# A change to a kernel

A Trainium2 kernel in Tile. Each change is traced through the code before it is run; then its result is given, and at the end why.

## The inputs

From the reference program:

~~~python
kernel_name = 'mk_sandwich_d1_jaxref_r4_0ae248'
_drawn_inputs = setup_inputs
def setup_inputs(seed: int=0):
    np.random.seed(seed)
    _w = jnp.asarray
    def _L0_attn_setup():
        import jax, jax.numpy as jnp
        import numpy as np
        B, S, D = (4, 512, 256)
        H, K = (16, 64)
        EPS = 0.001
        key = jax.random.key(seed)
        ks = jax.random.split(key, 11)
        s = 0.02
        return {'x': jax.random.normal(ks[0], (B, S, D), jnp.float32), 'Wq': jax.random.normal(ks[1], (D, H, K), jnp.float32) * s, 'bq': jnp.zeros((H, K), jnp.float32), 'Wk': jax.random.normal(ks[2], (D, H, K), jnp.float32) * s, 'bk': jnp.zeros((H, K), jnp.float32), 'Wv': jax.random.normal(ks[3], (D, H, K), jnp.float32) * s, 'bv': jnp.zeros((H, K), jnp.float32), 'Wo': jax.random.normal(ks[4], (H, K, D), jnp.float32) * s, 'bo': jnp.zeros((D,), jnp.float32), 'gamma': jnp.ones((D,), jnp.float32), 'beta': jnp.zeros((D,), jnp.float32)}
    _L0_attn_in = _L0_attn_setup()
    def _L0_ffn_setup():
        import jax, jax.numpy as jnp
        import numpy as np
        DIM = 256
        HIDDEN = 768
        SCALE = 1.0 / 127.0
        def _dequant(w_int, dtype):
            return w_int.astype(dtype) * jnp.asarray(SCALE, dtype)
        key = jax.random.key(seed)
        k_x, k_g, k_u, k_d = jax.random.split(key, 4)
        x = jax.random.normal(k_x, (4, 512, DIM), dtype=jnp.float32)
        w_gate = jax.random.randint(k_g, (HIDDEN, DIM), -127, 128, dtype=jnp.int32)
        w_up = jax.random.randint(k_u, (HIDDEN, DIM), -127, 128, dtype=jnp.int32)
        w_down = jax.random.randint(k_d, (DIM, HIDDEN), -127, 128, dtype=jnp.int32)
        return {'x': x, 'w_gate': w_gate, 'w_up': w_up, 'w_down': w_down}
    _L0_ffn_in = _L0_ffn_setup()
    _d = {'L0_attn_x': _L0_attn_in['x'], 'L0_attn_Wq': _L0_attn_in['Wq'], 'L0_attn_bq': _L0_attn_in['bq'], 'L0_attn_Wk': _L0_attn_in['Wk'], 'L0_attn_bk': _L0_attn_in['bk'], 'L0_attn_Wv': _L0_attn_in['Wv'], 'L0_attn_bv': _L0_attn_in['bv'], 'L0_attn_Wo': _L0_attn_in['Wo'], 'L0_attn_bo': _L0_attn_in['bo'], 'L0_attn_gamma': _L0_attn_in['gamma'], 'L0_attn_beta': _L0_attn_in['beta'], 'L0_ffn_w_gate': _L0_ffn_in['w_gate'], 'L0_ffn_w_up': _L0_ffn_in['w_up'], 'L0_ffn_w_down': _L0_ffn_in['w_down']}
    _x0 = _d['L0_attn_x']
    _d['L0_attn_x'] = jax.random.normal(jax.random.fold_in(jax.random.key(seed), 1), (2, 2048, 256), dtype=_x0.dtype)
    del _x0
    return _d
def setup_inputs(seed=0):
    import zlib
    import numpy as np
    out = dict(_drawn_inputs(seed))
    spreads = {'L0_attn_bq': (0.0, 0.8),
     'L0_attn_bk': (0.0, 2.0),
     'L0_attn_bv': (0.0, 0.349),
     'L0_attn_bo': (0.0, 0.1),
     'L0_attn_gamma': (1.0, 0.2),
     'L0_attn_beta': (0.0, 0.1)}
    factors = {'L0_attn_Wq': 8.0, 'L0_attn_Wk': 8.0, 'L0_attn_Wv': 8.0}
    for name, (base, spread) in spreads.items():
        noise = np.random.default_rng([zlib.crc32(name.encode()), seed]).standard_normal(out[name].shape)
        drawn = base * np.exp(spread * noise) if base else spread * noise
        out[name] = jnp.asarray(drawn.astype(out[name].dtype))
    for name, factor in factors.items():
        out[name] = (out[name] * factor).astype(out[name].dtype)
    return out
~~~

## The kernel

This version passes the check below.

~~~python
from contextlib import ExitStack
import concourse.bass as bass
import concourse.tile as tile
from concourse import mybir
from concourse.masks import make_identity
from concourse._compat import with_exitstack
F32 = mybir.dt.float32
F32R = mybir.dt.float32r
I32 = mybir.dt.int32
AF = mybir.ActivationFunctionType
ALU = mybir.AluOpType
AX = mybir.AxisListType
PSUM = bass.MemoryType.PSUM
P = 128
LN_EPS = 1e-5
ATTN_EPS = 1e-3
WSCALE = 1.0 / 127.0
@with_exitstack
def kernel_body(
    ctx: ExitStack,
    tc: tile.TileContext,
    x: bass.AP,
    Wq: bass.AP,
    bq: bass.AP,
    Wk: bass.AP,
    bk: bass.AP,
    Wv: bass.AP,
    bv: bass.AP,
    Wo: bass.AP,
    bo: bass.AP,
    gamma: bass.AP,
    beta: bass.AP,
    w_gate: bass.AP,
    w_up: bass.AP,
    w_down: bass.AP,
    out: bass.AP,
):
    nc = tc.nc
    B, S, D = x.shape
    H, K = Wq.shape[1:]
    HID = w_gate.shape[0]
    DC = D // P
    NT = S // P
    NP = H // 2
    QB = 512
    NQ = S // QB
    QT = QB // P
    HC = HID // P
    TB = 512
    TT = TB // P
    NC = S // TB
    QSCALE = float(K) ** -0.5
    assert K == 64 and DC == 2 and NT == 16 and NQ == 4 and NP % 2 == 0
    const = ctx.enter_context(tc.tile_pool(name="const", bufs=1))
    st = ctx.enter_context(tc.tile_pool(name="st", bufs=3))
    dram = ctx.enter_context(tc.tile_pool(name="dram", bufs=1, space=bass.MemoryType.DRAM))
    ident = const.tile([P, P], F32, name="ident")
    make_identity(nc, ident)
    ones = const.tile([P, K], F32, name="ones")
    nc.vector.memset(ones, 1.0)
    attn_dram = dram.tile([B, NC, P, TT, D], F32, name="attn_dram")
    x1_dram = dram.tile([B, NC, P, TT, D], F32, name="x1_dram")
    xT_dram = dram.tile([B, NC, P, 2, DC, TB], F32, name="xT_dram")
    wg_dram = dram.tile([P, 2, DC, HID], F32, name="wg_dram")
    wu_dram = dram.tile([P, 2, DC, HID], F32, name="wu_dram")
    wd_dram = dram.tile([P, 2, HC, D], F32, name="wd_dram")
    mvx = [const.tile([P, NT, 2], F32, name=f"mvx{b}") for b in range(B)]
    rsx = [const.tile([P, NT], F32, name=f"rsx{b}") for b in range(B)]
    def f32(t):
        return t.bitcast(F32)
    def ln_stats(src_tiles, mv, t0):
        for i, s in enumerate(src_tiles):
            bs = st.tile([P, 6], F32, tag="bs", name="bs")
            nc.vector.bn_stats(out=bs, in_=s)
            nc.vector.bn_aggr(out=mv[:, t0 + i, :], in_=bs)
    def ln_rstd(rs, var, n, eps):
        v = st.tile([P, n], F32, tag=f"nv{n}", name="nv")
        nc.vector.tensor_scalar(v, var, eps, None, ALU.add)
        g = st.tile([P, n], I32, tag=f"ng{n}", name="ng")
        nc.vector.tensor_scalar(g, v.bitcast(I32), -0.5, 1597463007.0, ALU.mult, ALU.add)
        h = st.tile([P, n], F32, tag=f"nh{n}", name="nh")
        nc.vector.tensor_scalar(h, v, -0.5, None, ALU.mult)
        y = g.bitcast(F32)
        for i in range(4):
            t = st.tile([P, n], F32, tag=f"nt{n}", name="nt")
            nc.vector.tensor_tensor(t, h, y, ALU.mult)
            t2 = st.tile([P, n], F32, tag=f"nu{n}", name="nu")
            nc.vector.tensor_tensor(t2, t, y, ALU.mult)
            d = rs if i == 3 else st.tile([P, n], F32, tag=f"ny{n}", name="ny")
            nc.vector.scalar_tensor_tensor(d, t2, 1.5, y, ALU.add, ALU.mult)
            y = d
    def ln_apply(dst, src, mean, rstd):
        nc.vector.tensor_scalar(dst, src, mean, rstd, ALU.subtract, ALU.mult)
    def x_like(ap, b, c):
        return ap[b, c * TB : (c + 1) * TB, :].rearrange("(t p) d -> p t d", p=P)
    def x_chunk(b, c):
        return x_like(x, b, c)
    def rows(ap, n):
        return ap.unsqueeze(1).to_broadcast([P, n, D])
    aw = ctx.enter_context(tc.tile_pool(name="aw", bufs=1))
    kp = ctx.enter_context(tc.tile_pool(name="kp", bufs=6))
    op = ctx.enter_context(tc.tile_pool(name="op", bufs=1))
    sp = ctx.enter_context(tc.tile_pool(name="sp", bufs=2))
    hd = ctx.enter_context(tc.tile_pool(name="hd", bufs=1))
    ps_m = ctx.enter_context(tc.tile_pool(name="ps_m", bufs=2, space=PSUM))
    def bank():
        return ps_m.tile([P, 512], F32, tag="m", name="misc")
    bo_bc = aw.tile([P, D], F32, name="bo_bc")
    nc.gpsimd.dma_start(out=bo_bc, in_=bo.partition_broadcast(P))
    gamma_bc = aw.tile([P, D], F32, name="gamma_bc")
    nc.gpsimd.dma_start(out=gamma_bc, in_=gamma.partition_broadcast(P))
    beta_bc = aw.tile([P, D], F32, name="beta_bc")
    nc.gpsimd.dma_start(out=beta_bc, in_=beta.partition_broadcast(P))
    bq_sb = aw.tile([P, NP], F32, name="bq_sb")
    nc.gpsimd.dma_start(out=bq_sb, in_=bq.rearrange("(g t) k -> (t k) g", t=2))
    bk_sb = aw.tile([P, NP], F32, name="bk_sb")
    nc.gpsimd.dma_start(out=bk_sb, in_=bk.rearrange("(g t) k -> (t k) g", t=2))
    xh = aw.tile([P, DC, S], F32R, tag="xh", name="xh")
    xl = aw.tile([P, DC, S], F32R, tag="xl", name="xl")
    acc = aw.tile([P, NT, D], F32, name="acc")
    wo, accs, raws, ctxs = {}, {}, {}, {}
    def split(dst, src):
        nc.scalar.copy(dst[:, 0], src)
        nc.vector.tensor_tensor(dst[:, 1], src, f32(dst[:, 0]), ALU.subtract)
    def sum_item(u):
        ps = bank()
        a = accs.pop(u)
        for e in range(2):
            nc.tensor.matmul(
                ps[e * K : (e + 1) * K, :], ones, a[:, e, :], start=True, stop=True
            )
        nc.vector.reciprocal(ps, ps)
        cx = op.tile([P, QB], F32, tag="cx", name="cx")
        nc.vector.tensor_tensor(cx, ps, raws.pop(u), ALU.mult)
        t = op.tile([P, 2, QB], F32R, tag="cs", name="cs")
        split(t, cx)
        ctxs[u] = t
    def wo_item(u, half):
        b, p, c = u
        t = ctxs[u]
        w = wo[b, p]
        ps = bank().rearrange("p (q d) -> p q d", q=2)
        for i in range(2):
            s = slice((2 * half + i) * P, (2 * half + i + 1) * P)
            for n, (ci, wi) in enumerate(((0, 0), (0, 1), (1, 0))):
                nc.tensor.matmul(
                    ps[:, i, :], t[:, ci, s], w[:, wi, :], start=n == 0, stop=n == 2
                )
        t0 = TT * c + 2 * half
        a = acc[:, t0 : t0 + 2, :]
        nc.vector.tensor_tensor(a, ps, a if p else rows(bo_bc, 2), ALU.add)
        if p == NP - 1:
            nc.sync.dma_start(
                out=attn_dram[b, c, :, 2 * half : 2 * half + 2, :],
                in_=a,
            )
        if half == 1:
            ctxs.pop(u)
    def head_jobs(b, j):
        c, half = j // 2, j % 2
        t0 = 2 * half
        h = {}
        def norm(dst, src, eps):
            mv = st.tile([P, 2, 2], F32, tag="mvh", name="mvh")
            ln_stats([src[:, i, :] for i in range(2)], mv, 0)
            rs = st.tile([P, 2], F32, tag="rsh", name="rsh")
            ln_rstd(rs, mv[:, :, 1], 2, eps)
            for i in range(2):
                ln_apply(dst[:, i, :], src[:, i, :], mv[:, i, 0:1], rs[:, i : i + 1])
        def j0():
            h["x"] = hd.tile([P, 2, D], F32, tag="hx", name="hx")
            nc.sync.dma_start(out=h["x"], in_=x_chunk(b, c)[:, t0 : t0 + 2, :])
            h["y"] = hd.tile([P, 2, D], F32, tag="hy", name="hy")
            nc.sync.dma_start(out=h["y"], in_=attn_dram[b, c, :, t0 : t0 + 2, :])
        def j1():
            h["l"] = hd.tile([P, 2, D], F32, tag="hl", name="hl")
            for i in range(2):
                k = c * TT + t0 + i
                ln_apply(
                    h["l"][:, i, :], h["x"][:, i, :], mvx[b][:, k, 0:1], rsx[b][:, k : k + 1]
                )
            nc.gpsimd.tensor_tensor(h["y"], h["y"], h["l"], ALU.add)
        def j2():
            a = hd.tile([P, 2, D], F32, tag="hl", name="ha")
            norm(a, h["y"], ATTN_EPS)
            nc.gpsimd.tensor_tensor(a, a, rows(gamma_bc, 2), ALU.mult)
            nc.gpsimd.tensor_tensor(a, a, rows(beta_bc, 2), ALU.add)
            h["a"] = a
        def j3():
            g = hd.tile([P, 2, D], F32, tag="hy", name="hg")
            norm(g, h["a"], LN_EPS)
            nc.gpsimd.tensor_tensor(h["x"], h["x"], g, ALU.add)
            nc.sync.dma_start(out=x1_dram[b, c, :, t0 : t0 + 2, :], in_=h["x"])
        def j4():
            h["n"] = hd.tile([P, 2, D], F32, tag="hl", name="hn")
            norm(h["n"], h["x"], LN_EPS)
        def j5():
            ps = bank()
            for dc in range(DC):
                for i in range(2):
                    nc.tensor.transpose(
                        ps[:, (2 * dc + i) * P : (2 * dc + i + 1) * P],
                        h["n"][:, i, dc * P : (dc + 1) * P],
                        ident,
                    )
            t = hd.tile([P, 2, 512], F32R, tag="ht", name="ht")
            split(t, ps)
            for w in range(2):
                nc.sync.dma_start(
                    out=xT_dram[b, c, :, w, :, t0 * P : (t0 + 2) * P],
                    in_=f32(t[:, w, :]).rearrange("p (d n) -> p d n", d=DC),
                )
        return [j0, j1, j2, j3, j4, j5]
    def prep_jobs():
        jobs = []
        def piece(w, dst, o, i0):
            src = hd.tile([P, 2 * P], I32, tag="wi", name="wi")
            nc.sync.dma_start(out=src, in_=w[o * P : (o + 1) * P, i0 * P : (i0 + 2) * P])
            f = hd.tile([P, 2 * P], F32, tag="wf", name="wf")
            nc.vector.tensor_copy(f, src)
            ps = bank()
            for i in range(2):
                nc.tensor.transpose(ps[:, i * P : (i + 1) * P], f[:, i * P : (i + 1) * P], ident)
            t = hd.tile([P, 2, 2 * P], F32R, tag="wt", name="wt")
            split(t, ps[:, : 2 * P])
            for k in range(2):
                nc.sync.dma_start(
                    out=dst[:, k, i0 : i0 + 2, o * P : (o + 1) * P],
                    in_=f32(t[:, k, :]).rearrange("p (i n) -> p i n", i=2),
                )
        for w, dst, no, ni in (
            (w_gate, wg_dram, HC, DC),
            (w_up, wu_dram, HC, DC),
            (w_down, wd_dram, DC, HC),
        ):
            for o in range(no):
                for i0 in range(0, ni, 2):
                    jobs.append(lambda w=w, dst=dst, o=o, i0=i0: piece(w, dst, o, i0))
        return jobs
    fwt = {}
    def load_ffn(which):
        if which < 2:
            t = aw.tile([P, 2, DC, HID], F32R, tag=("xh", "xl")[which], name=f"fw{which}")
            nc.sync.dma_start(out=f32(t), in_=(wg_dram, wu_dram)[which])
        else:
            i = 2 * (which - 2)
            t = kp.tile([P, 2, 2, D], F32R, tag="T1", name=f"fw{which}")
            nc.sync.dma_start(out=f32(t), in_=wd_dram[:, :, i : i + 2, :])
        fwt[which] = t
    units = [(b, p, c) for b in range(B) for p in range(NP) for c in range(NQ)]
    last = units[-1]
    with ExitStack() as actx:
        bw = actx.enter_context(tc.tile_pool(name="bw", bufs=1))
        wp = actx.enter_context(tc.tile_pool(name="wp", bufs=2))
        xcp = actx.enter_context(tc.tile_pool(name="xcp", bufs=1))
        qp = actx.enter_context(tc.tile_pool(name="qp", bufs=2))
        vp = actx.enter_context(tc.tile_pool(name="vp", bufs=5))
        natp = actx.enter_context(tc.tile_pool(name="natp", bufs=1))
        ptp = actx.enter_context(tc.tile_pool(name="ptp", bufs=5))
        ps_s = actx.enter_context(tc.tile_pool(name="ps_s", bufs=3, space=PSUM))
        ps_t = actx.enter_context(tc.tile_pool(name="ps_t", bufs=2, space=PSUM))
        ps_pv = actx.enter_context(tc.tile_pool(name="ps_pv", bufs=1, space=PSUM))
        bv_bc = bw.tile([P, H * K], F32, name="bv_bc")
        nc.gpsimd.dma_start(
            out=bv_bc, in_=bv.rearrange("h k -> (h k)").partition_broadcast(P)
        )
        T2 = []
        for i in range(2):
            t = bw.tile([K + 1, 2, TB], F32R, name=f"T2_{i}")
            nc.vector.memset(f32(t[K : K + 1, :, :]), 1.0)
            T2.append(t)
        wqk, wv, T1, QA, QBt, V, nm, pts, pvs = ({} for _ in range(9))
        def raw_w():
            return wp.tile([P, 512], F32, tag="raw", name="raw_w", bufs=1)
        def load_wqk(b, p):
            r = raw_w().rearrange("p (i c n) -> p i c n", i=2, c=DC)
            for i, w in enumerate((Wq, Wk)):
                nc.sync.dma_start(
                    out=r[:, i].rearrange("p c (h k) -> p c h k", k=K),
                    in_=w[:, 2 * p : 2 * p + 2, :].rearrange("(c p) h k -> p c h k", p=P),
                )
            t = wp.tile([P, 2, 2, DC, P], F32R, tag="wqk", name="wqk")
            split(t, r)
            wqk[b, p] = t
        def load_wv(b, pg):
            r = raw_w().rearrange("p (c n) -> p c n", c=DC)
            nc.sync.dma_start(
                out=r.rearrange("p c (h k) -> p c h k", k=K),
                in_=Wv[:, 4 * pg : 4 * pg + 4, :].rearrange("(c p) h k -> p c h k", p=P),
            )
            t = wp.tile([P, 2, DC, 4 * K], F32R, tag="wv", name="wv", bufs=1)
            split(t, r)
            wv[b, pg] = t
        def load_wo(b, p):
            r = raw_w()[:, :D]
            nc.sync.dma_start(
                out=r, in_=Wo[2 * p : 2 * p + 2].rearrange("t k d -> (t k) d")
            )
            t = op.tile([P, 2, D], F32R, tag="wo", name="wo", bufs=2)
            split(t, r)
            wo[b, p] = t
        def x_load(b, c):
            t = xcp.tile([P, TT, D], F32, tag="xc", name="xc")
            nc.sync.dma_start(out=t, in_=x_chunk(b, c))
            return t
        def x_stats(b, c, t):
            ln_stats([t[:, i, :] for i in range(TT)], mvx[b], c * TT)
            ln_rstd(
                rsx[b][:, c * TT : (c + 1) * TT], mvx[b][:, c * TT : (c + 1) * TT, 1], TT, LN_EPS
            )
        def x_norm(b, c, t):
            for i in range(TT):
                k = c * TT + i
                nc.gpsimd.tensor_scalar(
                    t[:, i, :], t[:, i, :], mvx[b][:, k, 0:1], rsx[b][:, k : k + 1],
                    ALU.subtract, ALU.mult,
                )
        def x_item(c, dc, t):
            ps = bank()
            for i in range(TT):
                nc.tensor.transpose(
                    ps[:, i * P : (i + 1) * P], t[:, i, dc * P : (dc + 1) * P], ident
                )
            s = slice(c * TB, (c + 1) * TB)
            nc.scalar.copy(xh[:, dc, s], ps)
            nc.vector.tensor_tensor(xl[:, dc, s], ps, f32(xh[:, dc, s]), ALU.subtract)
        def proj(w, i, c):
            ps = bank()
            s = slice(c * TB, (c + 1) * TB)
            n = 0
            for dc in range(DC):
                for wi, xx in ((0, xh), (0, xl), (1, xh)):
                    nc.tensor.matmul(
                        ps, w[:, wi, i, dc, :], xx[:, dc, s], start=n == 0, stop=n == 5
                    )
                    n += 1
            return ps
        def nat(ps, bias):
            h = natp.tile([P, TB], F32R, tag="nath", name="nath")
            nc.scalar.activation(h, ps, AF.Identity, bias=bias)
            l = natp.tile([P, TB], F32R, tag="natl", name="natl")
            nc.vector.scalar_tensor_tensor(l, ps, bias, f32(h), ALU.add, ALU.subtract)
            return h, l
        def k_item(b, p, c):
            t = kp.tile([P, 2, TB], F32R, tag="T1", name="T1")
            h, l = nat(proj(wqk[b, p], 1, c), bk_sb[:, p : p + 1])
            for e in range(2):
                r = slice(e * K, (e + 1) * K)
                nc.sync.dma_start(out=f32(t[0:K, e, :]), in_=f32(h[r, :]))
                nc.sync.dma_start(out=f32(t[K:P, e, :]), in_=f32(l[r, :]))
            T1[b, p, c] = t
        def t2_copy(u, j):
            nc.sync.dma_start(out=f32(T2[j % 2][0:K, :, :]), in_=f32(T1[u[0], u[1], j][0:K, :, :]))
        def q_item(b, p, c):
            h, l = nat(proj(wqk[b, p], 0, c), bq_sb[:, p : p + 1])
            a = qp.tile([P, 2, QB], F32R, tag="QA", name="QA")
            t = qp.tile([K + 1, 2, QB], F32R, tag="QB", name="QB")
            for e in range(2):
                r = slice(e * K, (e + 1) * K)
                nc.sync.dma_start(out=f32(a[0:K, e, :]), in_=f32(h[r, :]))
                nc.sync.dma_start(out=f32(a[K:P, e, :]), in_=f32(h[r, :]))
                nc.sync.dma_start(out=f32(t[0:K, e, :]), in_=f32(l[r, :]))
            QA[b, p, c], QBt[b, p, c] = a, t
        def v_item(b, pg, vi):
            c = vi // 2
            if vi % 2 == 0:
                V[b, pg, c] = vp.tile([P, 4, 4 * K], F32, tag="v", name="v")
            ps = bank().rearrange("p (t n) -> p t n", t=2)
            for j in range(2):
                s = slice((2 * vi + j) * P, (2 * vi + j + 1) * P)
                n = 0
                for dc in range(DC):
                    for xx, wi in ((xh, 0), (xh, 1), (xl, 0)):
                        nc.tensor.matmul(
                            ps[:, j, :], xx[:, dc, s], wv[b, pg][:, wi, dc, :],
                            start=n == 0, stop=n == 5,
                        )
                        n += 1
            t0 = (2 * vi) % 4
            nc.vector.tensor_tensor(
                V[b, pg, c][:, t0 : t0 + 2, :],
                ps,
                bv_bc[:, pg * 4 * K : (pg + 1) * 4 * K].unsqueeze(1).to_broadcast([P, 2, 4 * K]),
                ALU.add,
            )
        def max_piece(u, i):
            b, p, c = u
            if i == 0:
                nm[u] = sp.tile([P, 2, QT, 4], F32, tag="nm", name="nm")
            kc, e, qt = i // 8, (i // 4) % 2, i % 4
            s = ps_s.tile([P, 512], F32, tag="s", name="s")
            nc.tensor.matmul(
                s,
                QA[u][:, e, qt * P : (qt + 1) * P],
                T1[b, p, kc][:, e, :],
                start=True,
                stop=True,
            )
            nc.vector.tensor_reduce(nm[u][:, e, qt, kc : kc + 1], s, AX.X, ALU.max, negate=True)
        def m_item(u):
            n8 = sp.tile([P, 2 * QT], F32, tag="n8", name="n8")
            nc.vector.tensor_reduce(
                n8, nm.pop(u).rearrange("p e q c -> p (e q) c"), AX.X, ALU.min
            )
            for e in range(2):
                ps = bank()
                for qt in range(QT):
                    j = e * QT + qt
                    nc.tensor.transpose(ps[0:1, qt * P : (qt + 1) * P], n8[:, j : j + 1], ident)
                nc.scalar.copy(QBt[u][K : K + 1, e, :], ps[0:1, :])
        def scores(u, kt):
            b, p, c = u
            pt = ptp.tile([P, 2, QB], F32, tag="pt", name="pt")
            j = kt // 4
            s = slice((kt % 4) * P, (kt % 4 + 1) * P)
            for e in range(2):
                ps = ps_t.tile([P, QB], F32, tag="t", name="t")
                nc.tensor.matmul(ps, T1[b, p, j][:, e, s], QA[u][:, e, :], start=True, stop=False)
                nc.tensor.matmul(ps, T2[j % 2][:, e, s], QBt[u][:, e, :], start=False, stop=True)
                nc.scalar.activation(pt[:, e, :], ps, AF.Exp, scale=QSCALE)
            pts[u, kt] = pt
            if kt == 1:
                accs[u] = sp.tile([P, 2, QB], F32, tag="acc", name="accs")
                nc.gpsimd.tensor_tensor(accs[u], pts[u, 0], pt, ALU.add)
            elif kt > 1:
                nc.gpsimd.tensor_tensor(accs[u], accs[u], pt, ALU.add)
        def pv(u, kt):
            b, p, c = u
            if kt == 0:
                pvs[u] = ps_pv.tile([P, QB], F32, tag="pv", name="pv")
            pt = pts.pop((u, kt))
            v = V[b, p // 2, kt // 4]
            for e in range(2):
                n = (p % 2) * 2 * K + e * K
                nc.tensor.matmul(
                    pvs[u][e * K : (e + 1) * K, :],
                    v[:, kt % 4, n : n + K],
                    pt[:, e, :],
                    start=kt == 0,
                    stop=kt == NT - 1,
                )
            if kt == NT - 1:
                raws[u] = op.tile([P, QB], F32, tag="raw", name="raw")
                nc.scalar.copy(raws[u], pvs.pop(u))
        prep = prep_jobs()
        def items(g):
            b, p, c = units[g]
            at = {}
            def put(step, f, *a):
                at.setdefault(step, []).append(lambda: f(*a))
            for j in range(1, NC):
                put(4 * j - 3, t2_copy, units[g], j)
            if g > 0:
                put(2, sum_item, units[g - 1])
                put(4, wo_item, units[g - 1], 0)
                put(5, wo_item, units[g - 1], 1)
            if g + 1 < len(units):
                put(0, q_item, *units[g + 1])
                put(13, t2_copy, units[g + 1], 0)
                put(14, m_item, units[g + 1])
            if b == 0 and 2 <= g and prep:
                put(11, prep.pop(0))
            if b == 1 and 2 <= p and c < 2 and (p - 2) * 2 + c < 2 * NC:
                for s, f in zip((1, 3, 6, 9, 12, 15), head_jobs(0, (p - 2) * 2 + c)):
                    put(s, f)
            left = len(units) - g
            if left <= 2:
                steps = ((1, 2, 3, 4, 5, 7), (8, 9, 10, 11, 12, 14))
                for i in range(2):
                    for s, f in zip(steps[i], head_jobs(1, 2 * (2 - left) + i)):
                        put(s, f)
            if left == 2:
                for i in range(4):
                    put(2 + 2 * i, load_ffn, i)
            if left == 1:
                put(6, load_ffn, 4)
            if b == 0 and p in (1, 2):
                j = (p - 1) * NQ + c
                if j < NC:
                    put(4, lambda j=j: x_stats(1, j, x_load(1, j)))
            nb, npair = (b, p + 1) if p + 1 < NP else (b + 1, 0)
            if nb == B:
                return at
            if c == 0:
                put(1, load_wo, nb, npair)
                put(2, load_wqk, nb, npair)
            if nb == b:
                k = {0: {}, 1: {7: 0}, 2: {7: 1}, 3: {5: 2, 9: 3}}[c]
                vsteps = {0: (12,), 1: (12,), 2: (), 3: (5, 6, 9, 10, 13, 14)}
            else:
                if c in (1, 2):
                    for j in ((0, 1, 2), (3,))[c - 1]:
                        tiles = {}
                        def norm(j=j, tiles=tiles):
                            tiles[0] = x_load(nb, j)
                            x_norm(nb, j, tiles[0])
                        put((1, 5, 9, 1)[j], norm)
                        for dc in range(DC):
                            put(
                                (4, 8, 12, 4)[j] + dc,
                                lambda j=j, dc=dc, tiles=tiles: x_item(j, dc, tiles[0]),
                            )
                k = {0: {}, 1: {}, 2: {7: 0, 10: 1}, 3: {5: 2, 9: 3}}[c]
                vsteps = {0: (), 1: (), 2: (12, 13), 3: (5, 6, 9, 10, 13, 14)}
            for s, j in k.items():
                put(s, k_item, nb, npair, j)
            if npair % 2 == 0:
                if c == 0:
                    put(3, load_wv, nb, npair // 2)
                done = sum(len(vsteps[i]) for i in range(c))
                for j, s in enumerate(vsteps[c]):
                    put(s, v_item, nb, npair // 2, done + j)
            return at
        npieces = [0] * NT
        for i in range(32):
            npieces[3 + i * 11 // 32] += 1
        first = units[0]
        load_wqk(0, 0)
        for c in range(NC):
            t = x_load(0, c)
            x_stats(0, c, t)
            x_norm(0, c, t)
            for dc in range(DC):
                x_item(c, dc, t)
            if c == 0:
                q_item(*first)
                load_wv(0, 0)
                load_wo(0, 0)
            k_item(0, 0, c)
            if c == 0:
                t2_copy(first, 0)
            if c > 0:
                for i in range(8):
                    max_piece(first, 8 * (c - 1) + i)
                v_item(0, 0, 2 * c - 2)
                v_item(0, 0, 2 * c - 1)
        for i in range(24, 32):
            max_piece(first, i)
        m_item(first)
        v_item(0, 0, 6)
        v_item(0, 0, 7)
        for g, u in enumerate(units):
            at = items(g)
            done = 0
            for kt in range(NT):
                scores(u, kt)
                if g + 1 < len(units):
                    for _ in range(npieces[kt]):
                        max_piece(units[g + 1], done)
                        done += 1
                for f in at.get(kt, []):
                    f()
                if kt % 2 == 0:
                    w = u if kt else (units[g - 1] if g else None)
                    if w is not None:
                        for k in ((kt - 2) % NT, (kt - 1) % NT):
                            pv(w, k)
        pv(last, NT - 2)
        pv(last, NT - 1)
    fs = ctx.enter_context(tc.tile_pool(name="fs", bufs=2))
    fh = ctx.enter_context(tc.tile_pool(name="fh", bufs=10))
    ps_g = ctx.enter_context(tc.tile_pool(name="ps_g", bufs=2, space=PSUM))
    ps_f = ctx.enter_context(tc.tile_pool(name="ps_f", bufs=2, space=PSUM))
    chunks = [(b, c) for b in range(B) for c in range(NC)]
    xTs, hTs, x1s = {}, {}, {}
    def ffn_load(ch):
        b, c = chunks[ch]
        t = fs.tile([P, 2, DC, TB], F32R, tag="xT", name="xT")
        nc.sync.dma_start(out=f32(t), in_=xT_dram[b, c])
        xTs[ch] = t
        t = fs.tile([P, TT, D], F32, tag="x1", name="x1")
        nc.sync.dma_start(out=t, in_=x1_dram[b, c])
        x1s[ch] = t
    def gate_up(ch, hc):
        xT = xTs[ch]
        gp = ps_g.tile([P, TB], F32, tag="g", name="gp")
        up = ps_g.tile([P, TB], F32, tag="u", name="up")
        for ps, w in ((gp, fwt[0]), (up, fwt[1])):
            n = 0
            for dc in range(DC):
                for wi, xi in ((0, 0), (0, 1), (1, 0)):
                    nc.tensor.matmul(
                        ps,
                        w[:, wi, dc, hc * P : (hc + 1) * P],
                        xT[:, xi, dc, :],
                        start=n == 0,
                        stop=n == 5,
                    )
                    n += 1
        sg = fs.tile([P, TB], F32, tag="sg", name="sg")
        nc.scalar.activation(sg, gp, AF.Sigmoid, scale=WSCALE)
        gs = fs.tile([P, TB], F32, tag="gs", name="gs")
        nc.vector.scalar_tensor_tensor(gs, gp, WSCALE, sg, ALU.mult, ALU.mult)
        hf = fs.tile([P, TB], F32, tag="hf", name="hf")
        nc.vector.scalar_tensor_tensor(hf, up, WSCALE * WSCALE, gs, ALU.mult, ALU.mult)
        t = fh.tile([P, 2, TB], F32R, tag="hT", name="hT")
        split(t, hf)
        hTs[ch, hc] = t
    def down(ch, g):
        b, c = chunks[ch]
        fp = ps_f.tile([P, 2, D], F32, tag="f", name="fp")
        for i in range(2):
            s = slice((2 * g + i) * P, (2 * g + i + 1) * P)
            n = 0
            for hc in range(HC):
                for hi, wi in ((0, 0), (0, 1), (1, 0)):
                    nc.tensor.matmul(
                        fp[:, i, :],
                        hTs[ch, hc][:, hi, s],
                        fwt[2 + hc // 2][:, wi, hc % 2, :],
                        start=n == 0,
                        stop=n == 3 * HC - 1,
                    )
                    n += 1
        mv = st.tile([P, 2, 2], F32, tag="mvo", name="mvo")
        ln_stats([fp[:, i, :] for i in range(2)], mv, 0)
        rs = st.tile([P, 2], F32, tag="rso", name="rso")
        ln_rstd(rs, mv[:, :, 1], 2, LN_EPS)
        o = fs.tile([P, 2, D], F32, tag="o", name="o")
        for i in range(2):
            ln_apply(o[:, i, :], fp[:, i, :], mv[:, i, 0:1], rs[:, i : i + 1])
        eng = nc.vector if ch == len(chunks) - 1 else nc.gpsimd
        eng.tensor_tensor(o, o, x1s[ch][:, 2 * g : 2 * g + 2, :], ALU.add)
        nc.sync.dma_start(
            out=x_like(out, b, c)[:, 2 * g : 2 * g + 2, :], in_=o
        )
    rest = [lambda: sum_item(last), None, lambda: wo_item(last, 0), lambda: wo_item(last, 1)]
    for j in range(4, 8):
        for f in head_jobs(1, j):
            rest += [f]
    work = []
    for ch in range(len(chunks)):
        for hc in range(HC):
            work.append((gate_up, ch, hc))
            if ch > 0 and hc == 1:
                work += [(down, ch - 1, g) for g in range(TT // 2)]
    work += [(down, len(chunks) - 1, g) for g in range(TT // 2)]
    ffn_load(0)
    for f, ch, i in work:
        f(ch, i)
        if f is gate_up:
            if i == 2 and ch + 1 < len(chunks):
                ffn_load(ch + 1)
            if rest:
                job = rest.pop(0)
                if job:
                    job()
_INS = [
    "L0_attn_x",
    "L0_attn_Wq",
    "L0_attn_bq",
    "L0_attn_Wk",
    "L0_attn_bk",
    "L0_attn_Wv",
    "L0_attn_bv",
    "L0_attn_Wo",
    "L0_attn_bo",
    "L0_attn_gamma",
    "L0_attn_beta",
    "L0_ffn_w_gate",
    "L0_ffn_w_up",
    "L0_ffn_w_down",
]
_OUTS = [((2, 2048, 256), "float32")]
def kernel(**inputs):
    import numpy as _np
    import concourse.bacc as _bacc
    import concourse.tile as _tile
    from concourse import mybir as _mybir
    from concourse.bass_utils import run_bass_kernel_spmd as _run
    nc = _bacc.Bacc("TRN2", target_bir_lowering=False, num_devices=1)
    arrays, args = {}, []
    for name in _INS:
        a = _np.ascontiguousarray(inputs[name])
        arrays[f"in_{name}_dram"] = a
        args.append(
            nc.dram_tensor(
                f"in_{name}_dram", a.shape, _mybir.dt.from_np(a.dtype), kind="ExternalInput"
            ).ap()
        )
    for i, (shape, dtype) in enumerate(_OUTS):
        dt = _mybir.dt.from_np(_np.dtype(dtype))
        args.append(nc.dram_tensor(f"out_{i}_dram", shape, dt, kind="ExternalOutput").ap())
    with _tile.TileContext(nc) as tc:
        kernel_body(tc, *args)
    r = _run(nc, [arrays], core_ids=[0])
    got = tuple(r.results[0][f"out_{i}_dram"] for i in range(len(_OUTS)))
    return got[0]
~~~

## The check

Each version is built for the chip and then run in the instruction-level simulator with its race detector on. The run must end, and the outputs must be finite and agree with the reference within bounds. A version can fail by a data race, a semaphore race, a deadlock, NaN or inf, wrong values, a read of memory that it has not written, or a refusal by the build. The simulator fills memory that was never written with NaN and refuses most reads of bytes that still belong to an earlier tile. Tile gives a tile its slot at its first write; tiles of one tag take their slots in the order in which the code first writes them, while other ready work may be reordered; a deadlock over slots is found when the kernel is built.

## Change 1, to the kernel above

~~~diff
--- before.py
+++ after.py
@@ -66,6 +66,7 @@
     wd_dram = dram.tile([P, 2, HC, D], F32, name="wd_dram")
     mvx = [const.tile([P, NT, 2], F32, name=f"mvx{b}") for b in range(B)]
     rsx = [const.tile([P, NT], F32, name=f"rsx{b}") for b in range(B)]
+    nbx = [const.tile([P, NT], F32, name=f"nbx{b}") for b in range(B)]
     def f32(t):
         return t.bitcast(F32)
     def ln_stats(src_tiles, mv, t0):
@@ -73,7 +74,8 @@
             bs = st.tile([P, 6], F32, tag="bs", name="bs")
             nc.vector.bn_stats(out=bs, in_=s)
             nc.vector.bn_aggr(out=mv[:, t0 + i, :], in_=bs)
-    def ln_rstd(rs, var, n, eps):
+    def ln_rstd(rs, nb, mv, n, eps):
+        var = mv[:, :, 1]
         v = st.tile([P, n], F32, tag=f"nv{n}", name="nv")
         nc.vector.tensor_scalar(v, var, eps, None, ALU.add)
         g = st.tile([P, n], I32, tag=f"ng{n}", name="ng")
@@ -81,16 +83,17 @@
         h = st.tile([P, n], F32, tag=f"nh{n}", name="nh")
         nc.vector.tensor_scalar(h, v, -0.5, None, ALU.mult)
         y = g.bitcast(F32)
-        for i in range(4):
+        for i in range(3):
             t = st.tile([P, n], F32, tag=f"nt{n}", name="nt")
             nc.vector.tensor_tensor(t, h, y, ALU.mult)
             t2 = st.tile([P, n], F32, tag=f"nu{n}", name="nu")
             nc.vector.tensor_tensor(t2, t, y, ALU.mult)
-            d = rs if i == 3 else st.tile([P, n], F32, tag=f"ny{n}", name="ny")
+            d = rs if i == 2 else st.tile([P, n], F32, tag=f"ny{n}", name="ny")
             nc.vector.scalar_tensor_tensor(d, t2, 1.5, y, ALU.add, ALU.mult)
             y = d
-    def ln_apply(dst, src, mean, rstd):
-        nc.vector.tensor_scalar(dst, src, mean, rstd, ALU.subtract, ALU.mult)
+        nc.vector.scalar_tensor_tensor(nb, mv[:, :, 0], -1.0, rs, ALU.mult, ALU.mult)
+    def ln_apply(dst, src, rstd, nbias):
+        nc.scalar.activation(dst, src, AF.Identity, bias=nbias, scale=rstd)
     def x_like(ap, b, c):
         return ap[b, c * TB : (c + 1) * TB, :].rearrange("(t p) d -> p t d", p=P)
     def x_chunk(b, c):
@@ -156,6 +159,8 @@
             )
         if half == 1:
             ctxs.pop(u)
+    def wide(name):
+        return hd.tile([P, 2, 512], F32, tag="ht", name=name)
     def head_jobs(b, j):
         c, half = j // 2, j % 2
         t0 = 2 * half
@@ -164,9 +169,10 @@
             mv = st.tile([P, 2, 2], F32, tag="mvh", name="mvh")
             ln_stats([src[:, i, :] for i in range(2)], mv, 0)
             rs = st.tile([P, 2], F32, tag="rsh", name="rsh")
-            ln_rstd(rs, mv[:, :, 1], 2, eps)
+            nb = st.tile([P, 2], F32, tag="nbh", name="nbh")
+            ln_rstd(rs, nb, mv, 2, eps)
             for i in range(2):
-                ln_apply(dst[:, i, :], src[:, i, :], mv[:, i, 0:1], rs[:, i : i + 1])
+                ln_apply(dst[:, i, :], src[:, i, :], rs[:, i : i + 1], nb[:, i : i + 1])
         def j0():
             h["x"] = hd.tile([P, 2, D], F32, tag="hx", name="hx")
             nc.sync.dma_start(out=h["x"], in_=x_chunk(b, c)[:, t0 : t0 + 2, :])
@@ -177,7 +183,7 @@
             for i in range(2):
                 k = c * TT + t0 + i
                 ln_apply(
-                    h["l"][:, i, :], h["x"][:, i, :], mvx[b][:, k, 0:1], rsx[b][:, k : k + 1]
+                    h["l"][:, i, :], h["x"][:, i, :], rsx[b][:, k : k + 1], nbx[b][:, k : k + 1]
                 )
             nc.gpsimd.tensor_tensor(h["y"], h["y"], h["l"], ALU.add)
         def j2():
@@ -203,7 +209,7 @@
                         h["n"][:, i, dc * P : (dc + 1) * P],
                         ident,
                     )
-            t = hd.tile([P, 2, 512], F32R, tag="ht", name="ht")
+            t = wide("ht").bitcast(F32R)
             split(t, ps)
             for w in range(2):
                 nc.sync.dma_start(
@@ -214,14 +220,14 @@
     def prep_jobs():
         jobs = []
         def piece(w, dst, o, i0):
-            src = hd.tile([P, 2 * P], I32, tag="wi", name="wi")
+            src = hd.tile([P, 2, D], F32, tag="hx", name="wi")[:, 0, :].bitcast(I32)
             nc.sync.dma_start(out=src, in_=w[o * P : (o + 1) * P, i0 * P : (i0 + 2) * P])
-            f = hd.tile([P, 2 * P], F32, tag="wf", name="wf")
+            f = hd.tile([P, 2, D], F32, tag="hy", name="wf")[:, 0, :]
             nc.vector.tensor_copy(f, src)
             ps = bank()
             for i in range(2):
                 nc.tensor.transpose(ps[:, i * P : (i + 1) * P], f[:, i * P : (i + 1) * P], ident)
-            t = hd.tile([P, 2, 2 * P], F32R, tag="wt", name="wt")
+            t = wide("wt").bitcast(F32R)[:, :, : 2 * P]
             split(t, ps[:, : 2 * P])
             for k in range(2):
                 nc.sync.dma_start(
@@ -252,11 +258,10 @@
     with ExitStack() as actx:
         bw = actx.enter_context(tc.tile_pool(name="bw", bufs=1))
         wp = actx.enter_context(tc.tile_pool(name="wp", bufs=2))
-        xcp = actx.enter_context(tc.tile_pool(name="xcp", bufs=1))
         qp = actx.enter_context(tc.tile_pool(name="qp", bufs=2))
         vp = actx.enter_context(tc.tile_pool(name="vp", bufs=5))
         natp = actx.enter_context(tc.tile_pool(name="natp", bufs=1))
-        ptp = actx.enter_context(tc.tile_pool(name="ptp", bufs=5))
+        ptp = actx.enter_context(tc.tile_pool(name="ptp", bufs=7))
         ps_s = actx.enter_context(tc.tile_pool(name="ps_s", bufs=3, space=PSUM))
         ps_t = actx.enter_context(tc.tile_pool(name="ps_t", bufs=2, space=PSUM))
         ps_pv = actx.enter_context(tc.tile_pool(name="ps_pv", bufs=1, space=PSUM))
@@ -269,7 +274,7 @@
             t = bw.tile([K + 1, 2, TB], F32R, name=f"T2_{i}")
             nc.vector.memset(f32(t[K : K + 1, :, :]), 1.0)
             T2.append(t)
-        wqk, wv, T1, QA, QBt, V, nm, pts, pvs = ({} for _ in range(9))
+        wqk, wv, T1, QA, QBt, V, nm, pts, pvs, qn = ({} for _ in range(10))
         def raw_w():
             return wp.tile([P, 512], F32, tag="raw", name="raw_w", bufs=1)
         def load_wqk(b, p):
@@ -300,21 +305,17 @@
             split(t, r)
             wo[b, p] = t
         def x_load(b, c):
-            t = xcp.tile([P, TT, D], F32, tag="xc", name="xc")
+            t = wide("xc").rearrange("p a (b d) -> p (a b) d", d=D)
             nc.sync.dma_start(out=t, in_=x_chunk(b, c))
             return t
         def x_stats(b, c, t):
             ln_stats([t[:, i, :] for i in range(TT)], mvx[b], c * TT)
-            ln_rstd(
-                rsx[b][:, c * TT : (c + 1) * TT], mvx[b][:, c * TT : (c + 1) * TT, 1], TT, LN_EPS
-            )
+            k = slice(c * TT, (c + 1) * TT)
+            ln_rstd(rsx[b][:, k], nbx[b][:, k], mvx[b][:, k, :], TT, LN_EPS)
         def x_norm(b, c, t):
             for i in range(TT):
                 k = c * TT + i
-                nc.gpsimd.tensor_scalar(
-                    t[:, i, :], t[:, i, :], mvx[b][:, k, 0:1], rsx[b][:, k : k + 1],
-                    ALU.subtract, ALU.mult,
-                )
+                ln_apply(t[:, i, :], t[:, i, :], rsx[b][:, k : k + 1], nbx[b][:, k : k + 1])
         def x_item(c, dc, t):
             ps = bank()
             for i in range(TT):
@@ -335,10 +336,10 @@
                     )
                     n += 1
             return ps
-        def nat(ps, bias):
-            h = natp.tile([P, TB], F32R, tag="nath", name="nath")
+        def nat(ps, bias, q=""):
+            h = natp.tile([P, TB], F32R, tag="nath" + q, name="nath")
             nc.scalar.activation(h, ps, AF.Identity, bias=bias)
-            l = natp.tile([P, TB], F32R, tag="natl", name="natl")
+            l = natp.tile([P, TB], F32R, tag="natl" + q, name="natl")
             nc.vector.scalar_tensor_tensor(l, ps, bias, f32(h), ALU.add, ALU.subtract)
             return h, l
         def k_item(b, p, c):
@@ -351,8 +352,10 @@
             T1[b, p, c] = t
         def t2_copy(u, j):
             nc.sync.dma_start(out=f32(T2[j % 2][0:K, :, :]), in_=f32(T1[u[0], u[1], j][0:K, :, :]))
+        def q_proj(b, p, c):
+            qn[b, p, c] = nat(proj(wqk[b, p], 0, c), bq_sb[:, p : p + 1], "q")
         def q_item(b, p, c):
-            h, l = nat(proj(wqk[b, p], 0, c), bq_sb[:, p : p + 1])
+            h, l = qn.pop((b, p, c))
             a = qp.tile([P, 2, QB], F32R, tag="QA", name="QA")
             t = qp.tile([K + 1, 2, QB], F32R, tag="QB", name="QB")
             for e in range(2):
@@ -450,12 +453,17 @@
                 at.setdefault(step, []).append(lambda: f(*a))
             for j in range(1, NC):
                 put(4 * j - 3, t2_copy, units[g], j)
+            if g == 0:
+                for i in range(8):
+                    put(2 * i, v_item, 0, 0, i)
             if g > 0:
-                put(2, sum_item, units[g - 1])
-                put(4, wo_item, units[g - 1], 0)
-                put(5, wo_item, units[g - 1], 1)
+                put(3, sum_item, units[g - 1])
+                put(5, wo_item, units[g - 1], 0)
+                put(6, wo_item, units[g - 1], 1)
             if g + 1 < len(units):
                 put(0, q_item, *units[g + 1])
+            if g + 2 < len(units):
+                put(13, q_proj, *units[g + 2])
                 put(13, t2_copy, units[g + 1], 0)
                 put(14, m_item, units[g + 1])
             if b == 0 and 2 <= g and prep:
@@ -486,7 +494,7 @@
                 put(2, load_wqk, nb, npair)
             if nb == b:
                 k = {0: {}, 1: {7: 0}, 2: {7: 1}, 3: {5: 2, 9: 3}}[c]
-                vsteps = {0: (12,), 1: (12,), 2: (), 3: (5, 6, 9, 10, 13, 14)}
+                vsteps = {0: (12,), 1: (12,), 2: (), 3: (6, 7, 10, 11, 14, 15)}
             else:
                 if c in (1, 2):
                     for j in ((0, 1, 2), (3,))[c - 1]:
@@ -501,7 +509,7 @@
                                 lambda j=j, dc=dc, tiles=tiles: x_item(j, dc, tiles[0]),
                             )
                 k = {0: {}, 1: {}, 2: {7: 0, 10: 1}, 3: {5: 2, 9: 3}}[c]
-                vsteps = {0: (), 1: (), 2: (12, 13), 3: (5, 6, 9, 10, 13, 14)}
+                vsteps = {0: (), 1: (), 2: (12, 13), 3: (6, 7, 10, 11, 14, 15)}
             for s, j in k.items():
                 put(s, k_item, nb, npair, j)
             if npair % 2 == 0:
@@ -513,32 +521,30 @@
             return at
         npieces = [0] * NT
         for i in range(32):
-            npieces[3 + i * 11 // 32] += 1
+            npieces[1 + i * 13 // 32] += 1
         first = units[0]
-        load_wqk(0, 0)
+        xs = [acc[:, c * TT : (c + 1) * TT, :] for c in range(NC)]
         for c in range(NC):
-            t = x_load(0, c)
-            x_stats(0, c, t)
-            x_norm(0, c, t)
+            nc.sync.dma_start(out=xs[c], in_=x_chunk(0, c))
+            if c == 0:
+                load_wqk(0, 0)
+        for c in range(NC):
+            x_stats(0, c, xs[c])
+            x_norm(0, c, xs[c])
             for dc in range(DC):
-                x_item(c, dc, t)
+                x_item(c, dc, xs[c])
             if c == 0:
+                q_proj(*first)
                 q_item(*first)
-                load_wv(0, 0)
-                load_wo(0, 0)
             k_item(0, 0, c)
             if c == 0:
                 t2_copy(first, 0)
-            if c > 0:
-                for i in range(8):
-                    max_piece(first, 8 * (c - 1) + i)
-                v_item(0, 0, 2 * c - 2)
-                v_item(0, 0, 2 * c - 1)
-        for i in range(24, 32):
-            max_piece(first, i)
+            for i in range(8):
+                max_piece(first, 8 * c + i)
+        load_wv(0, 0)
+        load_wo(0, 0)
         m_item(first)
-        v_item(0, 0, 6)
-        v_item(0, 0, 7)
+        q_proj(*units[1])
         for g, u in enumerate(units):
             at = items(g)
             done = 0
@@ -550,13 +556,13 @@
                         done += 1
                 for f in at.get(kt, []):
                     f()
-                if kt % 2 == 0:
-                    w = u if kt else (units[g - 1] if g else None)
+                if kt % 4 == 1:
+                    w = u if kt > 1 else (units[g - 1] if g else None)
                     if w is not None:
-                        for k in ((kt - 2) % NT, (kt - 1) % NT):
-                            pv(w, k)
-        pv(last, NT - 2)
-        pv(last, NT - 1)
+                        for k in range(4):
+                            pv(w, (kt - 5 + k) % NT)
+        for k in range(NT - 4, NT):
+            pv(last, k)
     fs = ctx.enter_context(tc.tile_pool(name="fs", bufs=2))
     fh = ctx.enter_context(tc.tile_pool(name="fh", bufs=10))
     ps_g = ctx.enter_context(tc.tile_pool(name="ps_g", bufs=2, space=PSUM))
@@ -594,7 +600,8 @@
         hf = fs.tile([P, TB], F32, tag="hf", name="hf")
         nc.vector.scalar_tensor_tensor(hf, up, WSCALE * WSCALE, gs, ALU.mult, ALU.mult)
         t = fh.tile([P, 2, TB], F32R, tag="hT", name="hT")
-        split(t, hf)
+        nc.scalar.copy(t[:, 0], hf)
+        nc.gpsimd.tensor_tensor(t[:, 1], hf, f32(t[:, 0]), ALU.subtract)
         hTs[ch, hc] = t
     def down(ch, g):
         b, c = chunks[ch]
@@ -615,10 +622,11 @@
         mv = st.tile([P, 2, 2], F32, tag="mvo", name="mvo")
         ln_stats([fp[:, i, :] for i in range(2)], mv, 0)
         rs = st.tile([P, 2], F32, tag="rso", name="rso")
-        ln_rstd(rs, mv[:, :, 1], 2, LN_EPS)
+        nb = st.tile([P, 2], F32, tag="nbo", name="nbo")
+        ln_rstd(rs, nb, mv, 2, LN_EPS)
         o = fs.tile([P, 2, D], F32, tag="o", name="o")
         for i in range(2):
-            ln_apply(o[:, i, :], fp[:, i, :], mv[:, i, 0:1], rs[:, i : i + 1])
+            ln_apply(o[:, i, :], fp[:, i, :], rs[:, i : i + 1], nb[:, i : i + 1])
         eng = nc.vector if ch == len(chunks) - 1 else nc.gpsimd
         eng.tensor_tensor(o, o, x1s[ch][:, 2 * g : 2 * g + 2, :], ALU.add)
         nc.sync.dma_start(
~~~

### Trace

1. The diff, hunk by hunk.
 - `nbx` is a new const tile pair of [P, 16].
 - `ln_rstd` takes `nb, mv`, runs three Newton trips and writes -mean*rstd. `ln_apply` moves to ScalarE.
 - `wide()` puts `xc`, `ht` and `wt` on hd tag "ht". `piece` reuses tags "hx" and "hy". Pool `xcp` goes.
 - `ptp` goes from 5 to 7 buffers.
 - `nat` gains tags "nathq" and "natlq". `q_item` splits into `q_proj` and `q_item`.
 - `items`: V of the first unit moves into g=0, sum/wo shift by one step, a new `if g + 2 < len(units)` appears, and `vsteps` shift.
 - `npieces` starts at 1. The prologue stages x in `acc`. `pv` runs in fours.
 - FFN: the low half of hT moves to gpsimd, and `nbo` is added.

2. Normalisation. `nb` is written after `rs`, and `nbx[b][:, k]` is written in `x_stats` before any `ln_apply`. In batch 1, `x_stats` runs at g=4..7 and `x_norm` at g=29 and g=30. ScalarE computes func(scale*in+bias) with [128,1] pointers, so rstd*x - mean*rstd is the same quantity. A start error of about 3.4% shrinks to roughly 2e-3, 5e-6 and 4e-11 over three trips, so fp32 rounding dominates. The values hold.

3. Space, in bytes per partition during attention.
 - const 1280; st about 1824 (19 small tags, three buffers, 32-byte padding); aw 52288; kp 24576.
 - op 12288; sp 8512; hd 2048*3+4096 = 10240; bw 12288; wp 14336.
 - qp 16384; vp 20480; natp 8192; ptp 28672.
 - The sum is about 211360. The Trainium skill's SBUF page gives about 208 KiB usable, 212992. It fits by about 1.6 KB. PSUM is unchanged at 2+3+2+1 = 8 banks.

4. Does tag "ht" with one buffer interleave two live tiles? Prep makes 6+6+6 = 18 pieces, used at g=2..19, step 11. `x_load` for stats is at g=4..7, step 4, and finishes within that call. At g=29 the chunks load at steps 1, 5 and 9; `x_item` runs at 4,5, then 8,9, then 12,13. At step 5 `x_item(0,1)` is put before `norm` of j=1. Prep is over by then, and head jobs occur only in b=1. No overlap arises. "hx" and "hy" in prep likewise end at g=19.

5. Staging in `acc`. The DMA writes `xs[c]`, ScalarE normalises in place, and PE transposes read it, all in the prologue. The first `wo_item`, at g=1, overwrites it with `rows(bo_bc, 2)` for p=0, and dependency tracking covers that write after read. Every chunk is loaded before `x_stats`.

6. pt depth. After scores at kt=5, tiles 0..5 are live (six); `pv` then frees 0..3. At kt=9, tiles 4..9 are live. Across a unit boundary, 12..15, 0 and 1 make six. Seven buffers suffice. `accs` at kt=1 uses `pts[u, 0]`, which is popped only at kt=5.

7. V. At g=0 items 2i run at steps 0..14: chunk 0 is complete at step 2 before `pv` at kt=5, chunk 1 at step 6 before kt=9, chunk 2 at 10 before 13, and chunk 3 at 14 before kt=1 of g=1. With five buffers, the new chunk 1 is written at c=3 step 6, after `pv` at kt=5 drained old chunk 0; steps 10 and 14 follow kt=9 and kt=13. No slot cycle results.

8. `raws` is set by `pv` 15 at kt=1 of the next unit, and `sum_item` is at step 3. `max_piece` starts at kt=1, after `q_item` at step 0; piece 16 falls at kt=7 after `k_item` 2 at step 5, and piece 24 at kt=10 after step 9. The last piece falls at kt=13, before `m_item` at 14.

9. `q_proj` lookahead. `q_proj(units[1])` precedes the loop; g makes units[g+2] at step 13, and g+1 pops it at step 0. (1,0,0) is projected at g=30 step 13 from chunk 0 of `xh`, rewritten at g=29. (0,7,3) is projected at g=29 step 13, before chunk 3 is overwritten at g=30. The data are right, and one live tile per "q" tag suffices.

10. Is the new guard's body only `q_proj`? The printed result is:
 `if g + 2 < len(units):` then `put(13, q_proj, *units[g + 2])`, `put(13, t2_copy, units[g + 1], 0)`, `put(14, m_item, units[g + 1])`.
 The two context lines keep their indentation, so they now belong to the new `if`. There are 2*8*4 = 64 units. At g=0 the guard is 2 < 64 and both run. At g=61 it is 63 < 64 and they serve units[62]. At g=62 it is 64 < 64, false: neither `t2_copy(units[63], 0)` nor `m_item(units[63])` is put. At g=63 neither condition holds. The prologue calls them only for `first`.

11. Consequence for QB. `q_item(units[63])` at g=62 step 0 allocates a fresh `QB` tile of K+1 rows and writes only `t[0:K, e, :]`. Row K is written solely by `nc.scalar.copy(QBt[u][K : K + 1, e, :], ps[0:1, :])` in `m_item`. At g=63, kt=0, `scores` does `nc.tensor.matmul(ps, T2[j % 2][:, e, s], QBt[u][:, e, :], ...)` over all 65 rows. Row 64 of that tile was never written under this tile; with two buffers its slot last held the QB of units[61], whose bytes lie there. The simulator refuses that read.

12. Consequence for T2. T2[0] at g=63, kt=0..3 still holds chunk 2 from g=62's `put(4 * j - 3, ...)` with j=2. That is stale but initialised data in a persistent tile, giving wrong values in the same matmul. It comes no earlier than the refused operand.

13. Remaining places. `split` replaced by gpsimd reads SBUF `hf` and `t` only, which is legal. `ln_apply` from PSUM `fp` on ScalarE is legal. The pool for `pv(last, 12..15)` is still open at the tail. No build refusal or slot cycle turned up.

14. Weighing: step 11 is certain on every schedule, because the write of row K for the last unit does not exist in the program. The stale T2 would only change values behind it. The forecast is a refused read of an unwritten QB row at the last unit.

Verdict before the run: it reads memory that it has not written, or goes out of bounds (chance of passing: 3 in 100).

### Result

The version read memory that it had not written, or went out of bounds.

~~~text
RuntimeError: Attempt to read data for sbuf tensor QB_26097 (id: 2570) accessed memory that's potentially conflicting with
  - QB_25387 (line 360, id: 2518)
~~~

## Trying a fix

Step 10 found this fault and step 11 its consequence. The message's reader, QB_26097 (id 2570), fits the last unit's QB, whose row K no `m_item` writes. QB_25387 (line 360, id 2518) is then likely the earlier tile of units[61] in the same slot. The repair must queue `t2_copy` and `m_item` under `g + 1 < len(units)` again.

~~~diff
--- before.py
+++ after.py
@@ -463,8 +463,8 @@
             if g + 1 < len(units):
                 put(0, q_item, *units[g + 1])
+                put(13, t2_copy, units[g + 1], 0)
+                put(14, m_item, units[g + 1])
             if g + 2 < len(units):
                 put(13, q_proj, *units[g + 2])
-                put(13, t2_copy, units[g + 1], 0)
-                put(14, m_item, units[g + 1])
             if b == 0 and 2 <= g and prep:
                 put(11, prep.pop(0))
~~~

At g=62 the guard is 63 < 64, so row K of the last QB and chunk 0 of T2[0] are both written before g=63 reads them. `q_proj` keeps its own bound and now follows `t2_copy` at step 13, and the two share no tile. No tag or byte is added. What remains is a second fault behind the first, such as a slot cycle or the tight SBUF total; the build already got past both, so a pass is likely. Chance of passing: 90 in 100.

The patched version passed the check.

The pass confirms that queuing `m_item` and `t2_copy` for the last unit cures the fault. It does not test the `t2_copy` line alone, and the patched version was not run on a chip. No order is added beyond what the kernel had before the change, and `q_proj` keeps its lookahead, so nothing of the change is given up. The printed lines show no other place with this slip.

## Why change 1 failed

The check states the deciding rule: most reads of bytes that still belong to an earlier tile are refused, and this matmul operand's read was. Before the change both puts stood under `if g + 1 < len(units):`, which holds at g=62. A chip would read the older maxima, a per-query shift that cancels in exact softmax. But `T2[0]` would hold chunk 2's keys for kt 0 to 3, making the low-order query term wrong; the size of that error was not measured.

The trace in hindsight. The forecast was right. Step 10 decided it by reading which lines the new guard covers and testing g=62, and step 11 drew the consequence; both hold. Recounted: the space sum is 211360 bytes, the prep jobs 18, pieces 16, 24 and 31 fall at kt 7, 10 and 13, and at most six pt tiles are live.

The result settles the QB read; that the slot held the QB of `units[61]` is likely, since the message gives tile names, ids and a line, but no unit. The stale `T2[0]` of step 12 comes from the same indentation and no run showed it on its own; the patched version lacks it. That version also settles the doubts on space, slots, V order and Newton trips, for the check only.

To carry over. When a lookahead guard is inserted into a schedule built by conditional `put` calls, check which following lines fall under it and run the last two iterations, listing for the final unit every write its tiles need.
